# A change to a kernel

A Trainium2 kernel in raw Bass. Each change is traced through the code before it is run; then its result is given, and at the end why.

## The inputs

From the reference program:

~~~python
kernel_name = 'mk_macaron_d2_jaxref_r8_7f5ae3'
~~~

The reference program's inputs, by name, type and shape:

~~~text
L0_attn_x: float32 [16, 256, 128]
L0_attn_Wsq: float32 [128, 128]
L0_attn_bsq: float32 [128]
L0_attn_Wsk: float32 [128, 128]
L0_attn_bsk: float32 [128]
L0_attn_Wsv: float32 [128, 128]
L0_attn_bsv: float32 [128]
L0_attn_Wg: float32 [16, 128]
L0_attn_bg: float32 [16]
L0_attn_Wq: float32 [128, 128]
L0_attn_bq: float32 [128]
L0_attn_Wk: float32 [128, 128]
L0_attn_bk: float32 [128]
L0_attn_Wv: float32 [128, 128]
L0_attn_bv: float32 [128]
L0_attn_Wo: float32 [128, 128]
L0_attn_bo: float32 [128]
L0_attn_temp: float32 [1, 16, 1, 1]
L0_ffn_W: float32 [128, 128]
L0_ffn_b: float32 [128]
L0_ffn_lora_down: float32 [4, 100]
L0_ffn_lora_up: float32 [50, 4]
L0_ffn_down_aux: float32 [100, 128]
L0_ffn_up_aux: float32 [128, 50]
L1_attn_Wq: float32 [128, 128]
L1_attn_Wk: float32 [128, 128]
L1_attn_Wv: float32 [128, 128]
L1_attn_Wg1: float32 [128, 16]
L1_attn_Wg2: float32 [16, 128]
L1_attn_bg2: float32 [128]
L1_attn_Wg: float32 [128, 128]
L1_attn_g_norm_w: float32 [8]
L1_attn_Wo: float32 [128, 128]
L1_ffn_w_q: float32 [128, 512]
L1_ffn_w_k: float32 [128, 512]
L1_ffn_w_gate: float32 [128, 64]
L1_ffn_value_experts: float32 [8, 8, 128, 64]
L1_ffn_output_experts: float32 [8, 8, 64, 128]
~~~

## The kernel

This version passes the check below. Parts that the changes do not touch are left out, as marked.

~~~python
from contextlib import ExitStack
import numpy as np
import concourse.bass as bass
from concourse import mybir
# ... lines 5 to 10 stand in the diff
P = 128
B, T, C = 16, 256, 128
TILES = T // P
LN_EPS = 1e-5
H, D = 16, 8
GLA_RANK = 16
# ... lines 17 to 22 stand in the diff
BLOCKS = 3
MASKED = -1e30
# ... lines 25 to 30 stand in the diff
class Chain:
    def __init__(self, eng, sem):
        self.eng, self.sem, self.base, self.n = eng, sem, 0, 0
    def link(self, ins, static=False):
        self.n += 1
        ins.then_inc(self.sem, 1)
        self.eng.wait_ge(self.sem, self.base + self.n)
        if static is not False:
            self.eng.memset(static[:], 0.0)
    def start(self, base):
        self.base, self.n = base, 0
def of(i, n=1, per=1):
    return (i + 1) * per + n
def before(i, n=1, per=1):
    return i * per + n
def credit(eng, sem, per=1):
    for _ in range(per):
        eng.nop().then_inc(sem, 1)
def ln_stats(dve, chain, s, x_tiles, tiles):
    for t in range(tiles):
        ins = dve.bn_stats(s.stats[:, t, :], x_tiles(t))
    chain.link(ins, static=s.scratch)
    for t in range(tiles):
        ins = dve.bn_aggr(s.mean_var[:, t, :], s.stats[:, t, :])
    chain.link(ins)
    dve.tensor_scalar(s.var_eps[:, 0:tiles], s.mean_var[:, 0:tiles, 1], LN_EPS, None,
                      ALU.add).then_inc(s.var_ready, 1)
def ln_apply(dve, s, x_tiles, tiles, n):
    wait(dve, s.rstd_ready, n + 1)
    wait(dve, s.norm_used, n)
    for t in range(tiles):
        ins = dve.tensor_scalar(s.norm[:, t, :], x_tiles(t), s.mean_var[:, t, 0:1], s.rstd[:, t:t + 1],
                                ALU.subtract, ALU.mult)
    ins.then_inc(s.norm_ready, 1)
def ln_power(pool, s, tiles, n):
    wait(pool, s.var_ready, n + 1)
# ... lines 67 to 72 stand in the diff
    s.var_eps = c.sb("var_eps", [P, tiles])
    s.rstd = c.sb("rstd", [P, tiles])
    s.norm = c.sb("norm", [P, tiles, C])
    s.scratch = c.sb("scratch", [P, 1])
    s.var_ready, s.rstd_ready, s.norm_ready, s.norm_used = c.sems(
# ... lines 78 to 80 left out
class Ctx:
# ... lines 82 to 88 left out
    def sb(self, name, shape, dt=F32):
        return self.stack.enter_context(self.nc.sbuf_tensor(f"{self.phase}_{name}", shape, dt))
    def sem(self, name):
        kept = self.k.sems.setdefault(self.kind, {})
# ... lines 93 to 95 left out
    def sems(self, *names):
        return [self.sem(name) for name in names]
def forget(pool, k, kind):
    for sem in k.sems[kind].values():
        pool.sem_clear(sem)
def phase_load(nc, k, dram):
    with Ctx(nc, k, "load") as c, nc.Block() as block:
# ... lines 103 to 118 left out
        t3 = c.sb("t3", [P, H])
# ... lines 120 to 129 left out
        def _(pool):
            pool.memset(k.minus_half[:], -0.5)
# ... lines 132 to 138 stand in the diff
            pe.wait_ge(loaded, 16 * (len(names) + 1))
            pe.wait_ge(made, 1)
# ... lines 141 to 150 left out
        def _(dve):
# ... lines 152 to 155 left out
            for t in range(TILES):
                dve.tensor_copy(k.bqk_rows[:, t, :], k.bank[3][:, 0:2 * C])
# ... lines 158 to 162 left out
            chain.link(dve.tensor_tensor(k.w_ffn[:], k.bank[2][:, 0:C], w["ffn_WT"][:], ALU.add))
            dve.tensor_scalar(k.w_ffn[:], k.w_ffn[:], 0.5, None, ALU.mult)
            dve.tensor_scalar(k.b_ffn[:], w["ffn_b"][:], 0.5, None, ALU.mult)
            dve.tensor_scalar(k.minus_bg[:], w["gla_bg"][:], -1.0, None, ALU.mult)
            dve.wait_ge(act_step, 4)
# ... lines 168 to 175 stand in the diff
        def _(act):
            act.wait_ge(temp_rows, 1)
# ... lines 178 to 180 left out
            act.activation(t2[:], t2[:], ACT.Exp, scale=-1.0).then_inc(act_step, 1)
            act.wait_ge(act_step, 3)
            act.activation(t2[:], t2[:], ACT.Ln, bias=1.0).then_inc(act_step, 1)
def phase_ffn(nc, k, name, kind="ffn"):
    steps = B * TILES // FFN_TILES
    with Ctx(nc, k, name, kind) as c, nc.Block() as block:
        s = Stage()
        s.minus_half = k.minus_half
        ln_buffers(s, c, FFN_TILES)
        nT = c.sb("nT", [P, FFN_TILES, P])
        nT_ready, y_ready, x_done = (c.sem(n) for n in ("nT_ready", "y_ready", "x_done"))
        dve_step = c.sem("dve_step")
        turned, y = k.bank[0], k.bank[1]
# ... lines 194 to 196 left out
        def _(dve):
# ... lines 198 to 201 left out
            with dve.Fori(0, steps) as i:
# ... lines 203 to 207 left out
                dve.tensor_tensor(x_now, x_now, y[:, :], ALU.add).then_inc(x_done, 1)
# ... lines 209 to 214 left out
        def _(pe):
            credit(pe, y_ready)
            with pe.Fori(0, steps) as i:
# ... lines 218 to 224 left out
                pe.wait_ge(x_done, before(i))
# ... lines 226 to 231 left out
        def _(act):
            credit(act, nT_ready)
            with act.Fori(0, steps) as i:
                act.wait_ge(s.norm_used, i + 1)
                act.wait_ge(y_ready, before(i))
                act.activation(nT[:].rearrange("p a c -> p (a c)"), turned[:, :], ACT.Copy).then_inc(nT_ready, 1)
def outer_and_scan(dve, s, v_banks, v_bias, n):
    dve.wait_ge(s.qkT_ready, of(n))
    dve.wait_ge(s.prod_ready, before(n, 2, 2))
    for chunk in range(D // 2):
        dve.wait_ge(s.v_ready, of(n, chunk + 1, D // 2))
        for e in (2 * chunk, 2 * chunk + 1):
# ... lines 244 to 248 left out
            ins.then_inc(s.kv_done, 1)
        if chunk == 0:
            dve.wait_ge(s.decay_ready, of(n))
        for e in (2 * chunk, 2 * chunk + 1):
            dve.wait_ge(s.kv_done, of(n, e + 1, D))
            dve.tensor_tensor_scan(s.M[:, e, :], s.decay[:], s.kv[:, e, :], 0.0, ALU.mult, ALU.add) \
               .then_inc(s.scan_done, 1)
def query_states(pool, s, n):
    half = D // 2
    pool.wait_ge(s.sum_ready, before(n))
    for j in range(2):
        pool.wait_ge(s.scan_done, of(n, half * (j + 1), D))
        e = slice(half * j, half * (j + 1))
        pool.tensor_tensor(s.prod[:, e, :], s.M[:, e, :], s.qT[:].unsqueeze(1).broadcast_to([P, half, T]),
                           ALU.mult).then_inc(s.prod_ready, 1)
def spread_values(pe, s, v_banks, w_v, n, banks_free):
    for chunk in range(D // 2):
        if chunk < 2:
            banks_free(chunk)
        else:
            pe.wait_ge(s.kv_done, of(n, 2 * (chunk - 1), D))
# ... lines 270 to 273 left out
def recurrence_buffers(s, c):
# ... lines 275 to 284 left out
    s.nT_ready, s.qkz_ready, s.qkT_ready, s.z_read, s.z_parts = c.sems(
        "nT_ready", "qkz_ready", "qkT_ready", "z_read", "z_parts")
    s.softplus_ready, s.decay_ready, s.v_ready, s.kv_done, s.scan_done = c.sems(
        "softplus_ready", "decay_ready", "v_ready", "kv_done", "scan_done")
    s.prod_ready, s.sum_ready, s.act_step, s.dve_step = c.sems(
        "prod_ready", "sum_ready", "act_step", "dve_step")
# ... lines 291 to 294 left out
def phase_mixer(nc, k, name, kind="mixer"):
    w = k.w
    with Ctx(nc, k, name, kind) as c, nc.Block() as block:
        s = Stage()
        s.minus_half = k.minus_half
# ... lines 300 to 332 stand in the diff
                pe.wait_ge(s.nT_ready, before(n))
                for t in range(TILES):
                    ins = pe.transpose(misc[:, t * P:(t + 1) * P], s.norm[:, t, :], w["ident"][:])
                ins.then_inc(s.norm_used, 1)
                pe.wait_ge(s.nT_ready, of(n))
                pe.wait_ge(s.qk_sb, before(n))
                pe.matmul(proj[:, 0:T], w["mix_q"][:], s.nT[:], start=True, stop=True)
                pe.matmul(proj[:, T:2 * T], w["mix_k"][:], s.nT[:], start=True, stop=True)
# ... lines 341 to 351 stand in the diff
                pe.wait_ge(s.hT_ready, of(n))
                for t in range(TILES):
# ... lines 354 to 369 stand in the diff
                    pe.wait_ge(s.kp_ready, of(i))
                if h == 2:
# ... lines 372 to 393 stand in the diff
                    ins = pe.transpose(misc[:, T + t * P:T + (t + 1) * P], s.on[:, t, :], w["ident"][:])
                ins.then_inc(s.on_turned, 1)
            def output(i):
                pe.wait_ge(s.onT_ready, of(i))
                for t in range(TILES):
                    out = o_bank[:, t * C:(t + 1) * C]
# ... lines 400 to 406 stand in the diff
                project(i + 1)
# ... lines 408 to 415 stand in the diff
                turn_qk(i + 1)
# ... lines 417 to 427 stand in the diff
                act.activation(s.kT[:], proj[:, T:2 * T], ACT.Identity, bias=w["mix_bk"][:])
                act.activation(s.qT[:], proj[:, 0:T], ACT.Identity, bias=w["mix_bq"][:]).then_inc(s.qkT_ready, 1)
                act.activation(s.z_relu[:], score_bank[2][:, 0:T], ACT.Relu, bias=w["mix_bg"][:])
                act.activation(s.z_exp[:], score_bank[2][:, 0:T], ACT.Abs, bias=w["mix_bg"][:]).then_inc(s.z_read, 1)
                act.wait_ge(s.z_read, of(n))
                chain.link(act.activation(s.z_exp[:], s.z_exp[:], ACT.Exp, scale=-1.0))
                act.activation(s.z_exp[:], s.z_exp[:], ACT.Ln, bias=1.0).then_inc(s.z_parts, 1)
                act.wait_ge(s.softplus_ready, of(n))
                act.activation(s.decay[:], s.softplus[:], ACT.Exp, scale=-1.0).then_inc(s.decay_ready, 1)
            def h_copy(n):
                act.wait_ge(s.sum_ready, of(n))
                act.activation(s.hT[:], v_banks[1][:, 0:T], ACT.Copy).then_inc(s.hT_ready, 1)
# ... lines 440 to 492 stand in the diff
                ln_stats(dve, chain, s, x_tile(k, n), TILES)
# ... lines 494 to 524 stand in the diff
            qk_rows(0)
# ... lines 526 to 532 stand in the diff
                qk_rows(i + 1)
# ... lines 534 to 540 stand in the diff
    SEL = TILES * NE
    SPREADS = PAIRS * NE // 2
    with Ctx(nc, k, name, kind) as c, nc.Block() as block:
        s = Stage()
        s.minus_half = k.minus_half
# ... lines 546 to 558 left out
        s.parts = c.sb("parts", [P, TILES, PARTS * EH])
        s.partsT = c.sb("partsT", [PARTS * EH, T], BF16)
        s.onehotT = c.sb("onehotT", [EH * NE, T], BF16)
        s.probs = c.sb("probs", [P, EH, CAUSAL])
        s.coef = c.sb("coef", [P, TILES * EH])
        s.o = c.sb("o", [P, TILES * EH, EK])
        s.oT = c.sb("oT", [P, PAIRS, T])
        s.picked = c.sb("picked", [P, 3, 2, T])
        s.taken = c.sb("taken", [P, SEL])
        s.nT_ready, s.q_psum, s.q_ready, s.k_psum, s.k_ready = c.sems(
            "nT_ready", "q_psum", "q_ready", "k_psum", "k_ready")
        s.logits_psum, s.gate_exp_ready, s.onehot_ready, s.rows_ready, s.max_done = c.sems(
            "logits_psum", "gate_exp_ready", "onehot_ready", "rows_ready", "max_done")
        s.parts_ready, s.small_turned, s.small_ready, s.experts_ready, s.selected = c.sems(
            "parts_ready", "small_turned", "small_ready", "experts_ready", "selected")
        s.gated, s.scores_ready, s.exp_done, s.o_psum, s.o_ready = c.sems(
            "gated", "scores_ready", "exp_done", "o_psum", "o_ready")
        s.o_turned, s.oT_ready, s.spread_ready, s.picked_ready, s.picked_used = c.sems(
            "o_turned", "oT_ready", "spread_ready", "picked_ready", "picked_used")
        s.x_done, s.dve_step = c.sems(
            "x_done", "dve_step")
        two, experts, misc, o_banks = k.bank[0:2], k.bank[2:4], k.bank[4], k.bank[5:8]
# ... lines 581 to 584 left out
        def o_group(b):
            first, count = b * OBANK, min(OBANK, results - b * OBANK)
            return first, count, o_banks[b][:, 0:count * (EK + 1)].rearrange("p (r e) -> p r e", e=EK + 1)
        @block.tensor
        def _(pe):
            for sem, per in ((s.q_psum, 2), (s.k_psum, 2), (s.logits_psum, 1), (s.rows_ready, EH), (s.small_turned, 1),
                             (s.experts_ready, SEL), (s.scores_ready, EH), (s.o_psum, 1), (s.o_turned, 1),
                             (s.spread_ready, SPREADS), (s.picked_used, SPREADS)):
                credit(pe, sem, per)
# ... lines 594 to 630 left out
            def scores(i, h):
                if h == 0:
                    pe.wait_ge(s.small_ready, of(i))
                if h >= 2:
                    pe.wait_ge(s.exp_done, of(i, h - 1, EH))
# ... lines 636 to 659 left out
            def weigh(i):
                pe.wait_ge(s.gated, of(i, 2, 2))
                pe.wait_ge(s.exp_done, of(i, EH, EH))
                pe.wait_ge(s.x_done, before(i))
                for h in range(EH):
                    value = [k.values[:, t, h, :] for t in range(TILES)]
                    pe.matmul(o_of(h, EK + 1), s.probs[:, h, 0:P], value[0], start=True, stop=True)
                    pe.matmul(o_of(EH + h, EK + 1), s.probs[:, h, P:2 * P], value[0], start=True, stop=False)
                    ins = pe.matmul(o_of(EH + h, EK + 1), s.probs[:, h, 2 * P:3 * P], value[1], start=False, stop=True)
                ins.then_inc(s.o_psum, 1)
            def turn_o(i):
                pe.wait_ge(s.o_ready, of(i))
                pe.wait_ge(s.k_ready, of(i + 1, 2, 2))
                for p in range(PAIRS):
                    for t in range(TILES):
                        at = (p % 2) * T + t * P
# ... lines 676 to 719 left out
        def _(act):
# ... lines 721 to 726 left out
            def projected(n, psum, dst, ready, scale):
                for b in range(2):
                    act.wait_ge(psum, of(n, b + 1, 2))
                    act.activation(dst[:, 2 * b:2 * b + 2, :].rearrange("p g t -> p (g t)"), experts[b][:, :], ACT.Copy,
                                   scale=scale).then_inc(ready, 1)
            def front(n):
# ... lines 733 to 736 left out
                act.activation(s.gates[:].rearrange("p r e -> p (r e)"), misc[:, T:T + TILES * EH * NE], ACT.Exp,
                               scale=-1.0).then_inc(s.gate_exp_ready, 1)
            front(0)
            with act.Fori(0, B) as i:
# ... lines 741 to 750 left out
                ins.then_inc(s.oT_ready, 1)
        @block.gpsimd
        def _(pool):
            credit(pool, s.gated, TILES)
            ln_power(pool, s, TILES, 0)
            with pool.Fori(0, B) as i:
                ln_power(pool, s, TILES, i + 1)
                for t in range(TILES):
                    pool.wait_ge(s.selected, of(i, NE * (t + 1), SEL))
                    pool.tensor_tensor(k.values[:, t, :, 0:EK], k.values[:, t, :, 0:EK],
                                       s.top_gate[:, t * EH:(t + 1) * EH].unsqueeze(2).broadcast_to([P, EH, EK]),
                                       ALU.mult).then_inc(s.gated, 1)
        @block.vector
        def _(dve):
            for sem, per in ((s.max_done, EH), (s.parts_ready, 1), (s.selected, SEL), (s.o_ready, 1), (s.picked_ready, SPREADS),
                             (s.x_done, 1), (s.onehot_ready, 1)):
                credit(dve, sem, per)
# ... lines 768 to 771 left out
            def route(n):
                wide = [P, TILES * EH, NE]
                dve.wait_ge(s.gate_exp_ready, of(n))
# ... lines 775 to 780 left out
                dve.tensor_tensor(s.onehot[:].rearrange("p t h e -> p (t h) e"), w["rank"][:],
                                  s.best[:].unsqueeze(2).broadcast_to(wide), ALU.is_equal).then_inc(s.onehot_ready, 1)
# ... lines 783 to 793 left out
            first = chain.n
            with dve.Fori(0, B) as i:
# ... lines 796 to 808 left out
                dve.tensor_copy(s.parts[:, :, (PARTS - 1) * EH:PARTS * EH], s.shift[:]).then_inc(s.parts_ready, 1)
# ... lines 810 to 824 left out
                dve.wait_ge(s.oT_ready, of(i))
                for g in range(SPREADS):
                    dve.wait_ge(s.spread_ready, of(i, g + 1, SPREADS))
                    dve.wait_ge(s.picked_used, of(i, g - 2, SPREADS))
                    dve.tensor_tensor(s.picked[:, g % 3], two[g % 2][:, :].rearrange("p (j t) -> p j t", t=T),
                                      s.oT[:, g // (NE // 2), :].unsqueeze(1).broadcast_to([P, 2, T]), ALU.mult).then_inc(s.picked_ready, 1)
# ... lines 831 to 834 left out
                ins.then_inc(s.x_done, 1)
                assert chain.n == 16, chain.n
def phase_gla(nc, k, name, kind="gla"):
    w = k.w
    with Ctx(nc, k, name, kind) as c, nc.Block() as block:
        s = Stage()
        s.minus_half = k.minus_half
        ln_buffers(s, c, TILES)
        recurrence_buffers(s, c)
        s.low = c.sb("low", [GLA_RANK, T])
        s.gate_exp = c.sb("gate_exp", [P, TILES * C])
# ... lines 846 to 859 stand in the diff
        o_heads = o_bank[:, 0:TILES * C].rearrange("p (t e h) -> p t h e", t=TILES, e=D)
        @block.tensor
        def _(pe):
            for sem, per in ((s.v_ready, D // 2), (s.sum_ready, 1), (s.qkz_ready, 1), (s.low_psum, 1),
                             (s.gate_psum, 1), (s.on_turned, 1), (s.out_ready, 1)):
                credit(pe, sem, per)
            def project(n):
# ... lines 867 to 877 left out
                pe.wait_ge(s.low_ready, of(n))
                pe.matmul(z_bank[:, T:2 * T], w["gla_g2"][:], s.low[:], start=True, stop=True).then_inc(s.qkz_ready, 1)
                spread_values(pe, s, v_banks, w["gla_v"], n,
                              lambda chunk: pe.wait_ge(s.kv_done, before(n, D // 2 + 2 * (chunk + 1), D)))
                pe.wait_ge(s.gate_ready, before(n))
# ... lines 883 to 885 left out
            def sum_states(n):
                pe.wait_ge(s.prod_ready, of(n, 2, 2))
                pe.wait_ge(s.on_ready, before(n))
                for t in range(TILES):
                    for e in range(D):
                        at = t * C + e * H
                        ins = pe.matmul(o_bank[:, at:at + H], s.prod[:, e, t * P:(t + 1) * P], w["sum_dh"][:], start=True, stop=True)
                ins.then_inc(s.sum_ready, 1)
            def output(i):
                pe.wait_ge(s.gated_ready, of(i))
                for t in range(TILES):
                    ins = pe.transpose(misc[:, T + t * P:T + (t + 1) * P], s.gated[:, t, :], w["ident"][:])
                ins.then_inc(s.on_turned, 1)
                pe.wait_ge(s.onT_ready, of(i))
                pe.wait_ge(s.x_done, before(i))
                for t in range(TILES):
                    ins = pe.matmul(out_bank[:, t * C:(t + 1) * C], s.onT[:, t * P:(t + 1) * P], w["gla_o"][:], start=True, stop=True)
                ins.then_inc(s.out_ready, 1)
            project(0)
            sum_states(0)
            with pe.Fori(0, B) as i:
                project(i + 1)
                output(i)
                sum_states(i + 1)
# ... lines 910 to 920 stand in the diff
                act.activation(s.low[:], z_bank[0:GLA_RANK, 0:T], ACT.Copy).then_inc(s.low_ready, 1)
                act.wait_ge(s.qkz_ready, of(n))
                act.activation(s.kT[:], proj[:, T:2 * T], ACT.Copy)
                act.activation(s.qT[:], proj[:, 0:T], ACT.Copy).then_inc(s.qkT_ready, 1)
                act.activation(s.z_relu[:], z_bank[:, T:2 * T], ACT.Relu, bias=k.minus_bg[:], scale=-1.0)
                act.activation(s.z_exp[:], z_bank[:, T:2 * T], ACT.Abs, bias=w["gla_bg"][:]).then_inc(s.z_read, 1)
                act.wait_ge(s.z_read, of(n))
                chain.link(act.activation(s.z_exp[:], s.z_exp[:], ACT.Exp, scale=-1.0))
                act.activation(s.z_exp[:], s.z_exp[:], ACT.Ln, bias=1.0).then_inc(s.z_parts, 1)
                act.wait_ge(s.softplus_ready, of(n))
                act.activation(s.decay[:], s.softplus[:], ACT.Exp, scale=-1.0 / GLA_NORM).then_inc(s.decay_ready, 1)
                act.wait_ge(s.gate_psum, of(n))
                act.activation(s.gate_exp[:], gate_bank[:, 0:TILES * C], ACT.Exp, scale=-1.0).then_inc(s.gate_exp_ready, 1)
            def square(n):
                act.wait_ge(s.sum_ready, of(n))
# ... lines 936 to 950 stand in the diff
                pool.tensor_tensor(s.softplus[:], s.z_relu[:], s.z_exp[:], ALU.add).then_inc(s.softplus_ready, 1)
            ln_power(pool, s, TILES, 0)
            softplus(0)
# ... lines 954 to 961 stand in the diff
                softplus(i + 1)
                query_states(pool, s, i + 1)
# ... lines 964 to 992 stand in the diff
                ins.then_inc(s.on_ready, 1)
                outer_and_scan(dve, s, v_banks, None, i + 1)
# ... lines 995 to 1001 stand in the diff
        @block.sync
        def _(sp):
            sp.dma_start(out.rearrange("b (t p) c -> p (b t) c", p=P), k.x[:, 0:B * TILES, :]).then_inc(stored, 16)
            sp.wait_ge(stored, 16)
def build(nc, dram, out):
    k = Stage()
    k.sems, k.stack = {}, ExitStack()
    with k.stack, Ctx(nc, k, "all") as c:
        k.bank = [c.stack.enter_context(nc.psum_tensor(f"bank{i}", [P, 512], F32)) for i in range(8)]
        k.x = c.sb("x", [P, B * TILES + FFN_TILES, C])
        k.w = {n: c.sb("w_" + n, list(a.shape), a.dtype) for n, a in dram.items() if n != "x"}
        k.minus_half = c.sb("minus_half", [P, 64])
        k.ones_row = c.sb("ones_row", [1, P])
        k.w_ffn = c.sb("w_ffn", [P, C])
        k.b_ffn = c.sb("b_ffn", [1, C])
# ... lines 1017 to 1027 stand in the diff
        phase_mixer(nc, k, "mixer")
        phase_ffn(nc, k, "ffn_b")
        phase_moe(nc, k, "moe_a")
# ... lines 1031 to 1035 left out
        return np.repeat(w.reshape(C, H, D).transpose(0, 2, 1), D, axis=2)
# ... lines 1037 to 1091 left out
~~~

## The check

Each version is built for the chip and then run in the instruction-level simulator with its race detector on. The run must end, and the outputs must be finite and agree with the reference within bounds. A version can fail by a data race, a semaphore race, a deadlock, NaN or inf, wrong values, a read of memory that it has not written, or a refusal by the build. The simulator fills memory that was never written with NaN and refuses most reads of bytes that still belong to an earlier tile. The race detector takes semaphore waits and drains, with what follows from them, as order. Queue order serves between TensorE's matmuls and transposes, except in the row-tile case below; on another engine it does not order a compute instruction's write after an earlier compute instruction's read, whatever the distance. It also counts as data races, when nothing orders them, two engines on one PSUM bank and 32-partition quadrant, reads included; two matmuls from different row tiles of one tiling mode into one bank and quadrant; and two Pool instructions in which different Q7 cores both read or both write the same 16 partitions, the cores being counted from each operand's start partition. A wait on an engine's compute instruction covers its earlier compute instructions. Most reads of SBUF or PSUM bytes last written under another tensor's name are refused, padding included.

## Change 1, to the kernel above

~~~diff
--- before.py
+++ after.py
@@ -5,6 +5,7 @@
 ALU = mybir.AluOpType
 ACT = mybir.ActivationFunctionType
 F32 = mybir.dt.float32
+F32R = mybir.dt.float32r
 BF16 = mybir.dt.bfloat16
 U32 = mybir.dt.uint32
 AX_X = mybir.AxisListType.X
@@ -17,6 +18,10 @@
 GLA_NORM = 16.0
 RMS_EPS = 1e-5
 L2_FLOOR = 1e-24
+ROOT_SCALE = 2.0 ** 18
+LANES = P // 32
+GROUPS = H // LANES
+SPLIT = 4
 EXP_SAFE = 80.0
 EH, EK, NE = 8, 64, 8
 PAIRS = EH // 2
@@ -25,6 +30,7 @@
 PARTS = 3
 OBANK = 6
 FFN_TILES = 4
+LOG_EXP_SET = "natural_log_exp_and_others"
 def wait(eng, sem, value):
     if not (isinstance(value, int) and value <= 0):
         eng.wait_ge(sem, value)
@@ -67,6 +73,15 @@
     wait(pool, s.norm_ready, n)
     pool.tensor_tensor(s.rstd[:, 0:tiles], s.var_eps[:, 0:tiles], s.minus_half[:, 0:tiles],
                        ALU.pow).then_inc(s.rstd_ready, 1)
+def root_guess(act, chain, s, z, n):
+    act.wait_ge(s.z_ready, of(n))
+    chain.link(act.activation(s.guess[:], z[:], ACT.Ln))
+    act.activation(s.guess[:], s.guess[:], ACT.Exp, scale=-0.5).then_inc(s.guess_ready, 1)
+def refine_root(dve, chain, s, z, n):
+    dve.wait_ge(s.guess_ready, of(n))
+    chain.link(dve.tensor_tensor(s.rs[:], s.guess[:], z[:], ALU.mult))
+    chain.link(dve.scalar_tensor_tensor(s.rs[:], s.rs[:], -0.5, s.guess[:], ALU.mult, ALU.mult))
+    return dve.scalar_tensor_tensor(s.rs[:], s.rs[:], 1.5, s.guess[:], ALU.add, ALU.mult)
 def ln_buffers(s, c, tiles):
     s.stats = c.sb("stats", [P, tiles, 6])
     s.mean_var = c.sb("mean_var", [P, tiles, 2])
@@ -132,7 +147,6 @@
             pool.memset(k.x[:, B * TILES:, :], 0.0)
             pool.memset(k.vaug[:], 1.0)
             pool.memset(k.values[:], 1.0)
-            pool.memset(k.qk_pad[:], 0.0)
             pool.memset(k.ones_row[:], 1.0).then_inc(made, 1)
         @block.tensor
         def _(pe):
@@ -168,8 +182,8 @@
             chain.link(dve.tensor_tensor(t3[:], t2[:], t1[:], ALU.add))
             dve.tensor_scalar(k.exp_shift[:], t3[:], EXP_SAFE, 0.0, ALU.subtract, ALU.max)
             for t in range(TILES):
-                dve.memset(k.l2_scale[:, t, H:2 * H], 1.0)
-                ins = dve.tensor_copy(k.l2_scale[:, t, 0:H], t3[:])
+                dve.memset(k.l2_scale[:, 1, t, :], ROOT_SCALE ** 0.5)
+                ins = dve.tensor_scalar(k.l2_scale[:, 0, t, :], t3[:], ROOT_SCALE ** 0.5, None, ALU.mult)
             chain.link(ins)
             chain.link(dve.tensor_scalar(k.exp_shift[:], k.exp_shift[:], -1.0, None, ALU.mult))
         @block.scalar
@@ -300,33 +314,37 @@
         ln_buffers(s, c, TILES)
         recurrence_buffers(s, c)
         s.hT = c.sb("hT", [P, T])
-        s.qk = c.sb("qk", [P, TILES, 2 * H, D])
-        s.qk_sq = c.sb("qk_sq", [P, TILES, 2 * H, D])
-        s.ss = c.sb("ss", [P, TILES * 2 * H])
-        s.rs = c.sb("rs", [P, TILES * 2 * H])
-        s.qp = c.sb("qp", [P, H // 4, T])
-        s.kp = c.sb("kp", [P, H // 4, T])
-        s.probs = c.sb("probs", [P, 3, 2 * T])
+        s.qk = c.sb("qk", [P, 2, TILES, C])
+        s.qk_sq = c.sb("qk_sq", [P, 2, TILES, C])
+        s.ss = c.sb("ss", [P, 2 * TILES * H])
+        s.guess = c.sb("guess", [P, 2 * TILES * H])
+        s.rs = c.sb("rs", [P, 2 * TILES * H])
+        s.parts = c.sb("parts", [P, 2, TILES * H, SPLIT, D], F32R)
+        s.qp = c.sb("qp", [P, GROUPS, T], F32R)
+        s.kp = c.sb("kp", [P, GROUPS, T], F32R)
+        s.probs = c.sb("probs", [P, 2 * LANES, 2 * T])
+        s.oT = c.sb("oT", [P, GROUPS, T])
         s.rden = c.sb("rden", [P, TILES, H, 1])
         s.on = c.sb("on", [P, TILES, C])
         s.onT = c.sb("onT", [P, T])
         s.hT_ready, s.qk_rows, s.v_rows, s.qk_sb, s.qk_sq_ready = c.sems(
             "hT_ready", "qk_rows", "v_rows", "qk_sb", "qk_sq_ready")
-        s.ss_ready, s.rs_ready, s.vaug_ready, s.qk_pad_ready, s.q_turned = c.sems(
-            "ss_ready", "rs_ready", "vaug_ready", "qk_pad_ready", "q_turned")
+        s.z_ready, s.guess_ready, s.vaug_ready, s.parts_ready, s.q_turned = c.sems(
+            "z_ready", "guess_ready", "vaug_ready", "parts_ready", "q_turned")
         s.k_turned, s.qp_ready, s.kp_ready, s.scores_ready, s.exp_done = c.sems(
             "k_turned", "qp_ready", "kp_ready", "scores_ready", "exp_done")
         s.pv_done, s.on_ready, s.on_turned, s.onT_ready, s.out_ready = c.sems(
             "pv_done", "on_ready", "on_turned", "onT_ready", "out_ready")
-        s.x_done, s.pool_step = c.sems(
-            "x_done", "pool_step")
+        s.x_done, s.normed, s.oT_ready, s.o_rows, s.q_high = c.sems(
+            "x_done", "normed", "oT_ready", "o_rows", "q_high")
         score_bank, o_bank, misc, proj, v_banks = k.bank[0:3], k.bank[3], k.bank[4], k.bank[5], k.bank[6:8]
-        o_view = o_bank[:, 0:TILES * H * (D + 1)].rearrange("p (t h e) -> p t h e", t=TILES, h=H)
+        sum_bank = [o_bank, misc]
+        o_rows = [score_bank[t][:, :].rearrange("p (h e) -> p h e", h=H) for t in range(TILES)]
         @block.tensor
         def _(pe):
             for sem, per in ((s.v_ready, D // 2), (s.sum_ready, 1), (s.qkz_ready, 1), (s.qk_rows, 1), (s.v_rows, 1),
-                             (s.q_turned, 1), (s.k_turned, 1), (s.scores_ready, H), (s.pv_done, H),
-                             (s.on_turned, 1), (s.out_ready, 1)):
+                             (s.q_turned, 1), (s.k_turned, 1), (s.scores_ready, H), (s.pv_done, GROUPS),
+                             (s.o_rows, 1), (s.on_turned, 1), (s.out_ready, 1)):
                 credit(pe, sem, per)
             def project(n):
                 pe.wait_ge(s.norm_ready, n + 1)
@@ -341,11 +359,12 @@
                 pe.matmul(score_bank[2][:, 0:T], w["mix_g"][:], s.nT[:], start=True, stop=True).then_inc(s.qkz_ready, 1)
                 spread_values(pe, s, v_banks, w["mix_v"], n,
                               lambda chunk: pe.wait_ge(s.kp_ready, before(n)))
-            def rows(n):
+            def sum_states(n):
                 pe.wait_ge(s.prod_ready, of(n, 2, 2))
                 for e in range(D):
                     ins = pe.matmul(v_banks[1][:, 0:T], w["sum_d"][:, e, :], s.prod[:, e, :], start=(e == 0), stop=(e == D - 1))
                 ins.then_inc(s.sum_ready, 1)
+            def rows(n):
                 for t in range(TILES):
                     ins = pe.matmul(v_banks[0][:, t * C:(t + 1) * C], s.nT[:, t * P:(t + 1) * P], w["v"][:], start=True, stop=True)
                 ins.then_inc(s.v_rows, 1)
@@ -354,16 +373,18 @@
                     ins = pe.matmul(proj[:, t * 2 * C:(t + 1) * 2 * C], s.hT[:, t * P:(t + 1) * P], w["qk"][:], start=True, stop=True)
                 ins.then_inc(s.qk_rows, 1)
             def turn_qk(n):
-                pe.wait_ge(s.qk_pad_ready, of(n))
+                pe.wait_ge(s.parts_ready, of(n))
                 pe.wait_ge(s.vaug_ready, of(n))
-                for banks, first, turned in ((score_bank, 0, s.q_turned), (v_banks, H, s.k_turned)):
-                    for g in range(H // 4):
+                for banks, which, turned in ((score_bank, 0, s.q_turned), (v_banks, 1, s.k_turned)):
+                    for g in range(GROUPS):
                         for t in range(TILES):
-                            at = (g % 2) * T + t * P
+                            at, first = (g % 2) * T + t * P, t * H + LANES * g
                             ins = pe.transpose(banks[g // 2][:, at:at + P],
-                                               k.qk_pad[:, t, first + 4 * g:first + 4 * g + 4, :].rearrange("p h e -> p (h e)"),
+                                               s.parts[:, which, first:first + LANES].rearrange("p h s e -> p (h s e)").bitcast(F32),
                                                w["ident"][:])
                     ins.then_inc(turned, 1)
+            def lane(j):
+                return slice(32 * j, 32 * (j + 1))
             def scores(i, h):
                 if h == 0:
                     pe.wait_ge(s.qp_ready, of(i))
@@ -372,22 +393,30 @@
                     pe.wait_ge(s.z_read, of(i + 1))
                 if h >= 3:
                     pe.wait_ge(s.exp_done, of(i, h - 2, H))
-                lane = slice(32 * (h % 4), 32 * (h % 4) + D)
                 for kt in range(TILES):
-                    ins = pe.matmul(score_bank[h % 3][:, kt * T:(kt + 1) * T], s.kp[lane, h // 4, kt * P:(kt + 1) * P],
-                                    s.qp[lane, h // 4, :], start=True, stop=True)
+                    ins = pe.matmul(score_bank[h % 3][:, kt * T:(kt + 1) * T], s.kp[lane(h % LANES), h // LANES, kt * P:(kt + 1) * P],
+                                    s.qp[lane(h % LANES), h // LANES, :], start=True, stop=True)
                 ins.then_inc(s.scores_ready, 1)
-            def weigh(i, h):
-                if h == 0:
+            def weigh(i, g):
+                if g == 0:
                     pe.wait_ge(s.x_done, before(i))
                     pe.wait_ge(s.vaug_ready, of(i))
-                pe.wait_ge(s.exp_done, of(i, h + 1, H))
-                for qt in range(TILES):
-                    for kt in range(TILES):
-                        at = kt * T + qt * P
-                        ins = pe.matmul(o_view[:, qt, h, :], s.probs[:, h % 3, at:at + P], k.vaug[:, kt, h, :],
+                if g >= 2:
+                    pe.wait_ge(s.oT_ready, of(i, g - 1, GROUPS))
+                pe.wait_ge(s.exp_done, of(i, LANES * (g + 1), H))
+                for kt in range(TILES):
+                    for j in range(LANES):
+                        h = LANES * g + j
+                        ins = pe.matmul(sum_bank[g % 2][lane(j), 0:T], k.vaug[:, kt, h, :],
+                                        s.probs[:, h % (2 * LANES), kt * T:(kt + 1) * T],
                                         start=(kt == 0), stop=(kt == TILES - 1))
                 ins.then_inc(s.pv_done, 1)
+            def turn_back(i):
+                pe.wait_ge(s.oT_ready, of(i, GROUPS, GROUPS))
+                for t in range(TILES):
+                    for g in range(GROUPS):
+                        ins = pe.transpose(score_bank[t][:, g * P:(g + 1) * P], s.oT[:, g, t * P:(t + 1) * P], w["ident"][:])
+                ins.then_inc(s.o_rows, 1)
             def turn_o(i):
                 pe.wait_ge(s.on_ready, of(i))
                 for t in range(TILES):
@@ -400,7 +429,9 @@
                     pe.matmul(out, s.onT[:, t * P:(t + 1) * P], w["o"][:], start=True, stop=False)
                     ins = pe.matmul(out, k.ones_row[:], w["bo"][:], start=False, stop=True)
                 ins.then_inc(s.out_ready, 1)
+            lag = LANES + 1
             project(0)
+            sum_states(0)
             rows(0)
             turn_qk(0)
             with pe.Fori(0, B) as i:
@@ -408,8 +439,10 @@
                 for h in range(H + 2):
                     if h < H:
                         scores(i, h)
-                    if h >= 2:
-                        weigh(i, h - 2)
+                    if h >= lag and (h - lag) % LANES == 0:
+                        weigh(i, (h - lag) // LANES)
+                sum_states(i + 1)
+                turn_back(i)
                 rows(i + 1)
                 turn_o(i)
                 output(i)
@@ -417,11 +450,13 @@
         @block.scalar
         def _(act):
             for sem, per in ((s.nT_ready, 1), (s.qkT_ready, 1), (s.z_read, 1), (s.z_parts, 1), (s.decay_ready, 1),
-                             (s.exp_done, H), (s.hT_ready, 1), (s.onT_ready, 1), (s.qk_sq_ready, 1), (s.qp_ready, 1)):
+                             (s.exp_done, H), (s.hT_ready, 1), (s.onT_ready, 1), (s.qk_sq_ready, 1), (s.qp_ready, 1),
+                             (s.guess_ready, 1), (s.oT_ready, GROUPS), (s.q_high, 1)):
                 credit(act, sem, per)
+            nc.scalar.preload_act_table_set(LOG_EXP_SET)
             chain = Chain(act, s.act_step)
             def project(n):
-                chain.start(n)
+                chain.start(2 * n)
                 act.wait_ge(s.norm_used, n + 1)
                 act.activation(s.nT[:], misc[:, 0:T], ACT.Copy).then_inc(s.nT_ready, 1)
                 act.wait_ge(s.qkz_ready, of(n))
@@ -440,53 +475,61 @@
             def square(n):
                 act.wait_ge(s.qk_sb, of(n))
                 act.activation(s.qk_sq[:], s.qk[:], ACT.Square).then_inc(s.qk_sq_ready, 1)
+            def q_high(n):
+                act.wait_ge(s.normed, of(n))
+                act.activation(s.parts[:, 0, :, 0:2, :], s.qk[:, 0].rearrange("p t (h e) -> p (t h) e", e=D).unsqueeze(2)
+                               .broadcast_to([P, TILES * H, 2, D]), ACT.Copy).then_inc(s.q_high, 1)
             def q_copy(n):
                 act.wait_ge(s.q_turned, of(n))
                 for b in range(2):
                     ins = act.activation(s.qp[:, 2 * b:2 * b + 2, :].rearrange("p g t -> p (g t)"), score_bank[b][:, :], ACT.Copy)
                 ins.then_inc(s.qp_ready, 1)
+            def o_copy(i, g):
+                act.wait_ge(s.pv_done, of(i, g + 1, GROUPS))
+                act.activation(s.oT[:, g, :], sum_bank[g % 2][:, 0:T], ACT.Copy).then_inc(s.oT_ready, 1)
             project(0)
             h_copy(0)
             square(0)
+            root_guess(act, chain, s, s.ss, 0)
+            q_high(0)
             q_copy(0)
             with act.Fori(0, B) as i:
                 project(i + 1)
                 for h in range(H):
                     act.wait_ge(s.scores_ready, of(i, h + 1, H))
-                    act.wait_ge(s.pv_done, of(i, h - 2, H))
-                    act.activation(s.probs[:, h % 3, :], score_bank[h % 3][:, :], ACT.Exp,
+                    if h % LANES == 0:
+                        act.wait_ge(s.pv_done, of(i, h // LANES - 1, GROUPS))
+                    act.activation(s.probs[:, h % (2 * LANES), :], score_bank[h % 3][:, :], ACT.Exp,
                                    bias=k.exp_shift[:, h:h + 1]).then_inc(s.exp_done, 1)
+                    if h % LANES == LANES - 1 and h > LANES:
+                        o_copy(i, h // LANES - 1)
+                o_copy(i, GROUPS - 1)
                 h_copy(i + 1)
+                square(i + 1)
                 act.wait_ge(s.on_turned, of(i))
                 act.activation(s.onT[:], misc[:, T:2 * T], ACT.Copy).then_inc(s.onT_ready, 1)
-                square(i + 1)
+                root_guess(act, chain, s, s.ss, i + 1)
+                q_high(i + 1)
                 q_copy(i + 1)
         @block.gpsimd
         def _(pool):
             forget(pool, k, "ffn")
-            for sem, per in ((s.softplus_ready, 1), (s.prod_ready, 2), (s.rs_ready, 1)):
+            for sem, per in ((s.softplus_ready, 1), (s.prod_ready, 2)):
                 credit(pool, sem, per)
             def front(n):
                 pool.wait_ge(s.z_parts, of(n))
                 pool.tensor_tensor(s.softplus[:], s.z_relu[:], s.z_exp[:], ALU.add).then_inc(s.softplus_ready, 1)
                 query_states(pool, s, n)
-            def norms(n):
-                pool.wait_ge(s.ss_ready, of(n))
-                pool.tensor_tensor(s.rs[:], s.ss[:], s.minus_half[:, 0:TILES * 2 * H], ALU.pow).then_inc(s.pool_step, 1)
-                pool.wait_ge(s.pool_step, n + 1)
-                pool.tensor_tensor(s.rs[:], s.rs[:], k.l2_scale[:].rearrange("p t h -> p (t h)"), ALU.mult).then_inc(s.rs_ready, 1)
             ln_power(pool, s, TILES, 0)
             front(0)
             ln_power(pool, s, TILES, 1)
-            norms(0)
             with pool.Fori(0, B) as i:
                 front(i + 1)
                 ln_power(pool, s, TILES, i + 2)
-                norms(i + 1)
         @block.vector
         def _(dve):
-            for sem, per in ((s.kv_done, D), (s.scan_done, D), (s.qk_sb, 1), (s.vaug_ready, 1), (s.ss_ready, 1),
-                             (s.qk_pad_ready, 1), (s.kp_ready, 1), (s.on_ready, 1), (s.x_done, 1)):
+            for sem, per in ((s.kv_done, D), (s.scan_done, D), (s.qk_sb, 1), (s.vaug_ready, 1), (s.z_ready, 1),
+                             (s.normed, 1), (s.parts_ready, 1), (s.kp_ready, 1), (s.on_ready, 1), (s.x_done, 1)):
                 credit(dve, sem, per)
             chain = Chain(dve, s.dve_step)
             def norm_rows(n):
@@ -494,31 +537,43 @@
                 ln_apply(dve, s, x_tile(k, n), TILES, n)
             def qk_rows(n):
                 dve.wait_ge(s.qk_rows, of(n))
-                dve.tensor_tensor(s.qk[:].rearrange("p t h e -> p (t h e)"), proj[:, :],
-                                  k.bqk_rows[:].rearrange("p t c -> p (t c)"), ALU.add).then_inc(s.qk_sb, 1)
+                dve.tensor_tensor(s.qk[:].rearrange("p w t c -> p t w c"), proj[:, :].rearrange("p (t w c) -> p t w c", w=2, c=C),
+                                  k.bqk_rows[:].rearrange("p t (w c) -> p t w c", w=2), ALU.add).then_inc(s.qk_sb, 1)
                 dve.wait_ge(s.v_rows, of(n))
                 dve.tensor_tensor(k.vaug[:, :, :, 0:D].rearrange("p t h e -> p (t h) e"),
                                   v_banks[0][:, 0:TILES * C].rearrange("p (g e) -> p g e", e=D),
                                   k.bv_rows[:].rearrange("p t (h e) -> p (t h) e", e=D), ALU.add).then_inc(s.vaug_ready, 1)
+                heads = s.qk[:].rearrange("p w t (h e) -> p (w t h) e", e=D)
                 dve.wait_ge(s.qk_sq_ready, of(n))
-                chain.link(dve.tensor_reduce(s.ss[:], s.qk_sq[:].rearrange("p t h e -> p (t h) e"), AX_X, ALU.add))
-                dve.tensor_scalar(s.ss[:], s.ss[:], L2_FLOOR, None, ALU.max).then_inc(s.ss_ready, 1)
-                dve.wait_ge(s.rs_ready, of(n))
-                dve.tensor_tensor(k.qk_pad[:, :, :, 0:D].rearrange("p t h e -> p (t h) e"),
-                                  s.qk[:].rearrange("p t h e -> p (t h) e"),
-                                  s.rs[:].unsqueeze(2).broadcast_to([P, TILES * 2 * H, D]), ALU.mult).then_inc(s.qk_pad_ready, 1)
+                chain.link(dve.tensor_reduce(s.ss[:], s.qk_sq[:].rearrange("p w t (h e) -> p (w t h) e", e=D), AX_X, ALU.add))
+                dve.tensor_scalar(s.ss[:], s.ss[:], L2_FLOOR, ROOT_SCALE, ALU.max, ALU.mult).then_inc(s.z_ready, 1)
+                chain.link(refine_root(dve, chain, s, s.ss, n))
+                chain.link(dve.tensor_tensor(s.rs[:], s.rs[:], k.l2_scale[:].rearrange("p w t h -> p (w t h)"), ALU.mult))
+                dve.tensor_tensor(heads, heads, s.rs[:].unsqueeze(2).broadcast_to([P, 2 * TILES * H, D]),
+                                  ALU.mult).then_inc(s.normed, 1)
+                half = [P, TILES * H, 2, D]
+                q, kk = [s.qk[:, which].rearrange("p t (h e) -> p (t h) e", e=D).unsqueeze(2).broadcast_to(half)
+                         for which in range(2)]
+                dve.wait_ge(s.normed, of(n))
+                chain.link(dve.tensor_copy(s.parts[:, 1, :, 0:SPLIT:2, :], kk))
+                dve.tensor_tensor(s.parts[:, 1, :, 1:SPLIT:2, :], kk, s.parts[:, 1, :, 0:SPLIT:2, :].bitcast(F32), ALU.subtract)
+                dve.wait_ge(s.q_high, of(n))
+                dve.tensor_tensor(s.parts[:, 0, :, 2:SPLIT, :], q, s.parts[:, 0, :, 0:2, :].bitcast(F32),
+                                  ALU.subtract).then_inc(s.parts_ready, 1)
             def k_copy(n):
                 dve.wait_ge(s.k_turned, of(n))
                 for b in range(2):
                     ins = dve.tensor_copy(s.kp[:, 2 * b:2 * b + 2, :].rearrange("p g t -> p (g t)"), v_banks[b][:, :])
                 ins.then_inc(s.kp_ready, 1)
             def weighted(i):
-                dve.wait_ge(s.pv_done, of(i, H, H))
-                chain.link(dve.reciprocal(s.rden[:], o_view[:, :, :, D:D + 1]))
-                dve.tensor_tensor(s.on[:].rearrange("p t (h e) -> p (t h) e", e=D),
-                                  o_view[:, :, :, 0:D].rearrange("p t h e -> p (t h) e"),
-                                  s.rden[:].rearrange("p t h e -> p (t h) e").broadcast_to([P, TILES * H, D]),
-                                  ALU.mult).then_inc(s.on_ready, 1)
+                dve.wait_ge(s.o_rows, of(i))
+                for t in range(TILES):
+                    ins = dve.reciprocal(s.rden[:, t], o_rows[t][:, :, D:D + 1])
+                chain.link(ins)
+                for t in range(TILES):
+                    ins = dve.tensor_tensor(s.on[:, t, :].rearrange("p (h e) -> p h e", e=D), o_rows[t][:, :, 0:D],
+                                            s.rden[:, t].broadcast_to([P, H, D]), ALU.mult)
+                ins.then_inc(s.on_ready, 1)
             norm_rows(0)
             outer_and_scan(dve, s, v_banks, w["mix_bv"], 0)
             norm_rows(1)
@@ -526,7 +581,7 @@
             k_copy(0)
             first = chain.n
             with dve.Fori(0, B) as i:
-                chain.start(4 * i + first)
+                chain.start(9 * i + first)
                 outer_and_scan(dve, s, v_banks, w["mix_bv"], i + 1)
                 norm_rows(i + 2)
                 weighted(i)
@@ -534,7 +589,7 @@
                 dve.wait_ge(s.out_ready, of(i))
                 dve.tensor_tensor(x_seq(k, i), x_seq(k, i), o_bank[:, 0:TILES * C], ALU.add).then_inc(s.x_done, 1)
                 k_copy(i + 1)
-                assert chain.n == 4
+                assert chain.n == 9, chain.n
 def phase_moe(nc, k, name, kind="moe"):
     w = k.w
     CAUSAL = BLOCKS * P
@@ -846,14 +901,15 @@
         s.gate = c.sb("gate", [P, TILES * C])
         s.o_sq = c.sb("o_sq", [P, TILES, D, H])
         s.ms = c.sb("ms", [P, TILES * H])
+        s.guess = c.sb("guess", [P, TILES * H])
         s.rs = c.sb("rs", [P, TILES * H])
         s.on = c.sb("on", [P, TILES, C])
         s.gated = c.sb("gated", [P, TILES, C])
         s.onT = c.sb("onT", [P, T])
         s.low_psum, s.low_ready, s.gate_psum, s.gate_exp_ready, s.gate_ready = c.sems(
             "low_psum", "low_ready", "gate_psum", "gate_exp_ready", "gate_ready")
-        s.o_sq_ready, s.ms_ready, s.rs_ready, s.on_ready, s.gated_ready = c.sems(
-            "o_sq_ready", "ms_ready", "rs_ready", "on_ready", "gated_ready")
+        s.o_sq_ready, s.z_ready, s.guess_ready, s.on_ready, s.gated_ready = c.sems(
+            "o_sq_ready", "z_ready", "guess_ready", "on_ready", "gated_ready")
         s.on_turned, s.onT_ready, s.out_ready, s.x_done = c.sems(
             "on_turned", "onT_ready", "out_ready", "x_done")
         o_bank, out_bank, gate_bank, z_bank, misc, proj, v_banks = *k.bank[0:6], k.bank[6:8]
@@ -910,11 +966,13 @@
         @block.scalar
         def _(act):
             for sem, per in ((s.nT_ready, 1), (s.qkT_ready, 1), (s.z_read, 1), (s.z_parts, 1), (s.decay_ready, 1),
-                             (s.low_ready, 1), (s.gate_exp_ready, 1), (s.o_sq_ready, 1), (s.onT_ready, 1)):
+                             (s.low_ready, 1), (s.gate_exp_ready, 1), (s.o_sq_ready, 1), (s.onT_ready, 1),
+                             (s.guess_ready, 1)):
                 credit(act, sem, per)
+            nc.scalar.preload_act_table_set(LOG_EXP_SET)
             chain = Chain(act, s.act_step)
             def project(n):
-                chain.start(n)
+                chain.start(2 * n)
                 act.wait_ge(s.norm_used, n + 1)
                 act.activation(s.nT[:], misc[:, 0:T], ACT.Copy).then_inc(s.nT_ready, 1)
                 act.wait_ge(s.low_psum, of(n))
@@ -936,15 +994,17 @@
                 act.activation(s.o_sq[:].rearrange("p t e h -> p (t e h)"), o_bank[:, 0:TILES * C], ACT.Square).then_inc(s.o_sq_ready, 1)
             project(0)
             square(0)
+            root_guess(act, chain, s, s.ms, 0)
             with act.Fori(0, B) as i:
                 project(i + 1)
                 act.wait_ge(s.on_turned, of(i))
                 act.activation(s.onT[:], misc[:, T:2 * T], ACT.Copy).then_inc(s.onT_ready, 1)
                 square(i + 1)
+                root_guess(act, chain, s, s.ms, i + 1)
         @block.gpsimd
         def _(pool):
             forget(pool, k, "moe")
-            for sem, per in ((s.softplus_ready, 1), (s.prod_ready, 2), (s.rs_ready, 1), (s.gated_ready, 1)):
+            for sem, per in ((s.softplus_ready, 1), (s.prod_ready, 2), (s.gated_ready, 1)):
                 credit(pool, sem, per)
             def softplus(n):
                 pool.wait_ge(s.z_parts, of(n))
@@ -954,8 +1014,6 @@
             query_states(pool, s, 0)
             ln_power(pool, s, TILES, 1)
             with pool.Fori(0, B) as i:
-                pool.wait_ge(s.ms_ready, of(i))
-                pool.tensor_tensor(s.rs[:], s.ms[:], s.minus_half[:, 0:TILES * H], ALU.pow).then_inc(s.rs_ready, 1)
                 pool.wait_ge(s.on_ready, of(i))
                 pool.tensor_tensor(s.gated[:].rearrange("p t c -> p (t c)"), s.on[:].rearrange("p t c -> p (t c)"), s.gate[:],
                                    ALU.mult).then_inc(s.gated_ready, 1)
@@ -964,29 +1022,31 @@
                 ln_power(pool, s, TILES, i + 2)
         @block.vector
         def _(dve):
-            for sem, per in ((s.kv_done, D), (s.scan_done, D), (s.gate_ready, 1), (s.ms_ready, 1), (s.on_ready, 1),
+            for sem, per in ((s.kv_done, D), (s.scan_done, D), (s.gate_ready, 1), (s.z_ready, 1), (s.on_ready, 1),
                              (s.x_done, 1)):
                 credit(dve, sem, per)
             chain = Chain(dve, s.dve_step)
             def norm_rows(n):
                 ln_stats(dve, chain, s, x_tile(k, n), TILES)
                 ln_apply(dve, s, x_tile(k, n), TILES, n)
+            def mean_square(n):
+                dve.wait_ge(s.o_sq_ready, of(n))
+                chain.link(dve.tensor_reduce(s.ms[:].rearrange("p (t h) -> p t h", h=H),
+                                             s.o_sq[:].rearrange("p t e h -> p t h e"), AX_X, ALU.add))
+                dve.tensor_scalar(s.ms[:], s.ms[:], 1.0 / D, RMS_EPS, ALU.mult, ALU.add).then_inc(s.z_ready, 1)
             norm_rows(0)
             outer_and_scan(dve, s, v_banks, None, 0)
             norm_rows(1)
+            mean_square(0)
             first = chain.n
             with dve.Fori(0, B) as i:
-                chain.start(6 * i + first)
-                dve.wait_ge(s.o_sq_ready, of(i))
-                chain.link(dve.tensor_reduce(s.ms[:].rearrange("p (t h) -> p t h", h=H),
-                                             s.o_sq[:].rearrange("p t e h -> p t h e"), AX_X, ALU.add))
-                dve.tensor_scalar(s.ms[:], s.ms[:], 1.0 / D, RMS_EPS, ALU.mult, ALU.add).then_inc(s.ms_ready, 1)
+                chain.start(9 * i + first)
                 dve.wait_ge(s.gate_exp_ready, of(i))
                 chain.link(dve.tensor_scalar(s.gate[:], s.gate_exp[:], 1.0, None, ALU.add))
                 chain.link(dve.reciprocal(s.gate[:], s.gate[:]))
                 chain.link(dve.tensor_tensor(s.gate[:], gate_bank[:, 0:TILES * C], s.gate[:], ALU.mult))
                 dve.tensor_tensor(s.gate[:], s.gate[:], k.gnorm_rows[:].rearrange("p t c -> p (t c)"), ALU.mult).then_inc(s.gate_ready, 1)
-                dve.wait_ge(s.rs_ready, of(i))
+                chain.link(refine_root(dve, chain, s, s.ms, i))
                 for t in range(TILES):
                     ins = dve.tensor_tensor(s.on[:, t, :].rearrange("p (h e) -> p h e", e=D), o_heads[:, t],
                                             s.rs[:, t * H:(t + 1) * H].unsqueeze(2).broadcast_to([P, H, D]), ALU.mult)
@@ -995,7 +1055,8 @@
                 norm_rows(i + 2)
                 dve.wait_ge(s.out_ready, of(i))
                 dve.tensor_tensor(x_seq(k, i), x_seq(k, i), out_bank[:, 0:TILES * C], ALU.add).then_inc(s.x_done, 1)
-                assert chain.n == 6
+                mean_square(i + 1)
+                assert chain.n == 9, chain.n
 def phase_store(nc, k, out):
     with Ctx(nc, k, "store") as c, nc.Block() as block:
         stored = c.sem("stored")
@@ -1017,11 +1078,10 @@
         k.bqk_rows = c.sb("bqk_rows", [P, TILES, 2 * C])
         k.bv_rows = c.sb("bv_rows", [P, TILES, C])
         k.gnorm_rows = c.sb("gnorm_rows", [P, TILES, C])
-        k.l2_scale = c.sb("l2_scale", [P, TILES, 2 * H])
+        k.l2_scale = c.sb("l2_scale", [P, 2, TILES, H])
         k.exp_shift = c.sb("exp_shift", [P, H])
         k.minus_bg = c.sb("minus_bg", [P, 1])
-        k.vaug = c.sb("vaug", [P, TILES, H, D + 1])
-        k.qk_pad = c.sb("qk_pad", [P, TILES, 2 * H, 32])
+        k.vaug = c.sb("vaug", [P, TILES, H, 32])
         k.values = c.sb("values", [P, TILES, EH, EK + 1])
         phase_load(nc, k, dram)
         phase_ffn(nc, k, "ffn_a")
~~~

### Trace

1. Hunks in order.
   - Constants `F32R`, `ROOT_SCALE`, `LANES=4`, `GROUPS=4`, `SPLIT=4`, `LOG_EXP_SET`.
   - Helpers `root_guess` (ACT) and `refine_root` (DVE), touching `guess`, `rs`, `z_ready`, `guess_ready`.
   - phase_load: the `qk_pad` memset goes; `l2_scale` becomes [P,2,TILES,H] times 2^9.
   - Mixer buffers: `qk`/`qk_sq` become w-major; new `guess`, `parts` (F32R), `oT`; 8-slot `probs`; F32R `qp`/`kp`; `sum_bank` = banks 3 and 4.
   - Mixer PE: `sum_states` split off, new `weigh` by group, new `turn_back`.
   - Mixer ACT: `q_high`, `o_copy`, table preload. Pool: `norms` removed. DVE: longer `qk_rows`, `weighted` from banks 0 and 1, chain 9.
   - GLA: Pool power replaced by guess and refine; `mean_square` moved to the end of the trip; chain 9.
   - build: `l2_scale` shape, `vaug` last dim 32, `qk_pad` gone.

2. Chain counts. Mixer DVE per trip: `ln_stats` 2, `weighted` 1, reduce 1, refine 2+1, scale 1, `tensor_copy` of `kk` 1, total 9, as asserted. Setup: 2+2+6=10=`first`. GLA: gate 3, refine 3, norm 2, `mean_square` 1 = 9; setup 2+2+1=5. ACT, `chain.start(2 * n)`: `project(0)` waits 1, `root_guess` 2, trip 0 waits 3 and 4, last trip 33 and 34. Each `act_step` value has one producer, so these agree.

3. Newton step. `rs=g*z`, then `(rs*-0.5)*g`, then `(rs+1.5)*g`, which is g(1.5-0.5zg²). Mixer z is ss·2^18, so the root is 2^-9 too small; `l2_scale` holds 2^9 for k and t3·2^9 for q, in order w,t,h, the order of `ss`. `exp_shift` still uses plain t3. `vaug` columns D..31 stay 1.0 from the full memset. The values close.

4. Does `guess` or `ss` race? ACT writes `guess` after `z_ready` of(n); DVE's last read for n-1 was linked before that increment. DVE rewrites `ss` after `guess_ready` of n-1 and after its own linked read. In-place Ln to Exp is separated by `chain.link`. `rs` is rewritten after `dve.wait_ge(s.normed, of(n))` in the mixer. In GLA the read of `rs` for `on` precedes `on_ready`, Pool, PE and then `dve.wait_ge(s.out_ready, of(i))`. Ordered.

5. `qk` and `parts`. DVE scales `heads` in place after `qk_sq_ready`, so ACT's square has finished reading. `q_high` waits `normed`; DVE waits `q_high` before reading slots 0:2. k slots 0,2 are high and 1,3 low; q slots 0,1 high and 2,3 low. All four slots of both halves are written before the transpose, and products hh, hl, lh, ll are formed. Next-trip writes of `qk` and `parts` follow DVE's `k_turned` wait in `k_copy`; PE waited `parts_ready` before turning. That round trip orders DVE's write after its own earlier reads as well.

6. Operand legality. The widest DVE operands have three free dims, e.g. (32,2,8) and (t,w,c)=(2,2,128); the Trainium skill calls TENSOR_TENSOR three 3-D patterns, and these lines rest on reading that as free dims. Each tensor op has at most one PSUM input. `qp`/`kp` are written as F32R by ACT and DVE, and `parts` is bitcast to F32 for transposes against the F32 identity. Score matmuls take F32R on both sides, K=32 at partitions 0/32/64/96, M=128, N=256. The Trainium skill does not say float32r bars row tiles. Its forced col_grp is harmless with M=128.

7. `weigh` layout. `vaug[:, kt, h, :]` is [128,32], probs [128,256], output partitions 32j..32j+31, 256 columns. kt is outside j: start at kt=0 for lanes 0..3, then accumulation at kt=1. Does lane 1's start clear lane 0's bits? The PSUM page's zero region is bank × written quadrants, so no. Every weigh uses all 128 rows, so these are column tiles, not different row tiles. `turn_back` puts head 4g+j at column 128g+32j = 32h, matching `(h e)` with e=32.

8. probs slots. ACT at h=8 waits pv_done 4(i+1)+1: group 0 finished with slots 0..3. h=12 waits for group 1. At h=0, value 4i+3: group 2 of the previous trip is done; at i=0 the credit of 4 meets it. h=4 waits 4i+4. Safe.

9. PE trip: groups are weighed at h=5,9,13,17, so `range(H + 2)` reaches group 3. Could it deadlock? `weigh(0)` needs exps 0..3; scores 0..5 are already issued. ACT's `o_copy(0)` at h=7 needs group 0, which PE weighs before scores 6. `weigh(2)` waits oT 1, from h=7; `weigh(3)` waits oT 2, from h=11. ACT at h=15 waits group 2, weighed at PE h=13. The last copy then waits group 3. No cycle.

10. Tail of the trip. PE: `sum_states(i+1)`, `turn_back(i)`, `rows(i+1)`, `turn_o(i)`, `output(i)`, `turn_qk(i+1)`. ACT: `o_copy(3)`, `h_copy`, `square`, onT, guess, `q_high`, `q_copy`. DVE: `weighted(i)`, `qk_rows(i+1)`, x add, `k_copy`. `square` needs qk_sb, whose DVE predecessor needs `o_rows`, issued before `rows`. DVE's guess wait needs onT, which needs `on_ready` from `weighted`, already passed. No cycle. Pool's `front(i+1)` needs only z_parts, scans and sum credit.

11. Banks. Bank 3: group 0 waits `x_done` before(i), group 2 waits the copy of group 0, output follows all copies. Bank 4: `project` waits its nT copy before group 1; group 3 waits oT 2; `turn_o` follows all oT; the next `project` follows `onT_ready`. Banks 0/1: all exps precede `o_copy(3)` on ACT, so `turn_back` is covered; DVE's reads precede `parts_ready`, which `turn_qk` awaits. Bank 2: z is written after the oT wait of the previous trip, and scores 2 waits z_read. Consecutive row tiles use different banks; h and h+3 share one but wait on the exp. Banks 6/7: `sum_states` waits prod (all scans, hence kv reads); `turn_qk` waits `vaug_ready` and had `hT_ready`.

12. Removed `norms`: did it order anything else? `softplus` rewrite is covered by z_parts after the earlier decay; `prod` by `sum_ready`; `rstd` by `norm_ready`. `qT`/`kT` rewrites follow `h_copy`'s sum_ready. `oT`'s rewrite follows a later pv_done. Closed.

13. GLA order. `mean_square(i+1)` waits ACT's square, which needs `sum_ready(i+1)`; PE issues that after `output(i)`, and onT precedes square on ACT. PE's `sum_states(i+1)` waits on_ready(i), so o_bank and `o_sq` reads of i are finished. DVE reads o_bank after `guess_ready`, hence after ACT's read. Pool's gated(i) needs only the previous trip's guess. No cycle.

14. Space: mixer growth is 8192 parts + 10240 probs + 4096 oT + 256 guess + 2944 vaug − 8192 = 17536 bytes per partition. The full total rests on left-out weights; it cannot be formed here.

15. Nothing found fails. Riskiest access: `weigh` writing lanes of banks 3 and 4 while ACT copies them, closed by `pe.wait_ge(s.oT_ready, of(i, g - 1, GROUPS))`. Remaining doubt is the builder's view of F32R row tiles, F32R precision and total space. The forecast is a pass.

Verdict before the run: it passes the check (chance of passing: 80 in 100).

### Result

The version passed the check.

## Why change 1 passed

A near version failed with a data race:

~~~text
PsumBankConflict: PSUM bank conflict (core 0): PE WRITE(bank3) and the earlier Activation READ(bank3) both use PSUM bank 3, partitions 0-31, and nothing orders them: the earlier instruction is Activation instruction #44 and engine PE is only synchronized with Activation instructions through #43.
Prior Instruction I-788 : ACT Activation wait:S[mixer_pv_done]>=R[Activation_tmp_785] out=[dt.float32@mixer_oT_set:[[1024, 128], [1, 256]]] in=[dt.float32@bank3_set:[[512, 128], [1, 256]], 0, 1, 0] func=ActivationFunctionType.Copy  update:S[mixer_oT_ready]++1
[cut]
~~~

From that version to this one:

~~~diff
--- before.py
+++ after.py
@@ -339,4 +339,5 @@
             "x_done", "normed", "oT_ready", "o_rows", "q_high")
         score_bank, o_bank, misc, proj, v_banks = k.bank[0:3], k.bank[3], k.bank[4], k.bank[5], k.bank[6:8]
+        sum_bank = [o_bank, misc]
         o_rows = [score_bank[t][:, :].rearrange("p (h e) -> p h e", h=H) for t in range(TILES)]
         @block.tensor
@@ -407,5 +408,5 @@
                     for j in range(LANES):
                         h = LANES * g + j
-                        ins = pe.matmul(o_bank[lane(j), (g % 2) * T:(g % 2 + 1) * T], k.vaug[:, kt, h, :],
+                        ins = pe.matmul(sum_bank[g % 2][lane(j), 0:T], k.vaug[:, kt, h, :],
                                         s.probs[:, h % (2 * LANES), kt * T:(kt + 1) * T],
                                         start=(kt == 0), stop=(kt == TILES - 1))
@@ -486,5 +487,5 @@
             def o_copy(i, g):
                 act.wait_ge(s.pv_done, of(i, g + 1, GROUPS))
-                act.activation(s.oT[:, g, :], o_bank[:, (g % 2) * T:(g % 2 + 1) * T], ACT.Copy).then_inc(s.oT_ready, 1)
+                act.activation(s.oT[:, g, :], sum_bank[g % 2][:, 0:T], ACT.Copy).then_inc(s.oT_ready, 1)
             project(0)
             h_copy(0)
~~~

The weak spot is the four-group weighing, where PE writes a new head group while ACT copies an earlier one out of PSUM. `weigh` waits `pe.wait_ge(s.oT_ready, of(i, g - 1, GROUPS))` only for g >= 2, and that value proves the copy of group g-2, not of group g-1.

The wait is enough because `sum_bank = [o_bank, misc]` puts even groups in bank 3 and odd groups in bank 4. The copy of g-1 that may still be running reads the other bank.

The near version has the same waits, but both parities used `o_bank`, in column halves `(g % 2) * T`. Disjoint columns do not separate engines. The check text and the PSUM page set the rule by bank and 32-partition quadrant, reads included. The message names a PE write of bank 3, partitions 0-31, against ACT #44, a Copy into `mixer_oT_set`, with PE synchronized only through #43. The read starts at 0, so it is an even group's copy, likely group 0 against the first lane of group 1, which has no `oT_ready` wait.

Bank 4's other users are ordered too: `project` waits `nT_ready` after its transposes, and `turn_o` follows `turn_back`, which waits for all four copies.

On a chip. No chip run of this version is shown, and a pass in the simulator leaves that open.

The trace in hindsight. The forecast was right. Step 11 decided it, by pairing each group with its bank and with the copy before it. Step 15 credits the `oT_ready` wait alone; the near version had that wait too, so the alternation in `sum_bank` is the other half.

Step 10, "needs only z_parts, scans and sum credit": false for `front(i+1)`. `before(1)` is 2 and the credit is 1, so `sum_states(0)` must also have finished.

Step 13, "needs only the previous trip's guess", holds: DVE's `gate_exp_ready` wait, `of(i)`, is covered, since ACT issues `project(i)` before `root_guess` of the same sequence. The slip in step 10 makes no cycle.

The result settles for the check the space of step 14, the F32R row tiles and operand dims of step 6, and F32R precision. These had rested on left-out lines or a reading of the rules.

To carry over. When accumulation results are double-buffered in PSUM and the wait covers only the buffer before last, check that the two buffers lie in different banks (or quadrants), since column halves of one bank still conflict between PE and ACT.
